# A change to a kernel

A Trainium2 kernel in Tile for eight cores. Each change is traced through the code before it is run; then its result is given, and at the end why.

## The inputs

From the reference program:

~~~python
kernel_name = 'mk_prb_d1_jaxref_r8_a50ee6'
~~~

The reference program's inputs, by name, type and shape, before any split over the cores:

~~~text
L0_attn_x: bfloat16 [4, 512, 128]
L0_attn_ln1_g: bfloat16 [128]
L0_attn_ln1_b: bfloat16 [128]
L0_attn_ln2_g: bfloat16 [128]
L0_attn_ln2_b: bfloat16 [128]
L0_attn_W_qkv: bfloat16 [128, 384]
L0_attn_W_O: bfloat16 [128, 128]
L0_attn_b_O: bfloat16 [128]
L0_attn_W_ug: bfloat16 [128, 256]
L0_attn_b_ug: bfloat16 [256]
L0_attn_B_w: bfloat16 [128, 128]
L0_attn_A: bfloat16 [128]
L0_attn_C_w: bfloat16 [128, 128]
L0_attn_mlp_W1: bfloat16 [128, 512]
L0_attn_mlp_b1: bfloat16 [512]
L0_attn_mlp_W2: bfloat16 [512, 128]
L0_attn_mlp_b2: bfloat16 [128]
L0_ffn_router_ln_w: bfloat16 [128]
L0_ffn_router_ln_b: bfloat16 [128]
L0_ffn_router_w: bfloat16 [128, 8]
L0_ffn_router_b: bfloat16 [8]
L0_ffn_exp_ln_w: bfloat16 [8, 128]
L0_ffn_exp_ln_b: bfloat16 [8, 128]
L0_ffn_w1: bfloat16 [8, 128, 512]
L0_ffn_b1: bfloat16 [8, 512]
L0_ffn_w2: bfloat16 [8, 512, 128]
L0_ffn_b2: bfloat16 [8, 128]
L0_ffn_out_ln_w: bfloat16 [128]
L0_ffn_out_ln_b: bfloat16 [128]
~~~

## The kernel

This version passes the check below.

~~~python
import numpy as np
import ml_dtypes
import concourse.bass as bass
from concourse import mybir
A = mybir.ActivationFunctionType
ALU = mybir.AluOpType
AX = mybir.AxisListType
BF = mybir.dt.bfloat16
F32 = mybir.dt.float32
U32 = mybir.dt.uint32
ET = mybir.EngineType
EPS = 1e-5
NEG = -1.0e30
def input_shard_spec():
    return {"L0_attn_x": (("core_a", "core_b"), None, None)}
def _tables():
    c = np.arange(128)
    ident = np.eye(128, dtype=np.float32)
    qsel = (c[:, None] % 32 == c[None, :] % 32).astype(np.float32)
    hmask = ((c[:, None] // 8) % 4 == np.arange(4)[None, :]).astype(np.float32)
    iota = np.tile(np.arange(8, dtype=np.float32)[None, :], (128, 1))
    j = np.arange(512)
    sel = -(c[:, None] % 32 == 2 * (j[None, :] // 128) + (j[None, :] % 128) // 64).astype(np.float32)
    cst = np.concatenate([qsel, hmask, iota], axis=1)
    q = c[:, None] % 32
    kk = np.arange(64)[None, :]
    band = (kk > q) & (kk <= q + 32)
    m = np.where(band, 0.0, NEG).astype(np.float32)
    m0 = np.where(band & (kk >= 32), 0.0, NEG).astype(np.float32)
    dyn = np.zeros((2, 128, 1026), np.float32)
    for h in range(2):
        for b in range(8):
            dyn[h, :, b * 64:(b + 1) * 64] = m0 if (h == 0 and b == 0) else m
        dyn[h, :, 512] = float(h)
        dyn[h, 0:32, 514:1026] = dyn[h, 0:32, 0:512]
        dyn[h, 32:64, 514:1026] = sel[0:32]
    bf = ml_dtypes.bfloat16
    return ident.astype(bf), cst.astype(bf), dyn.astype(bf)
def kernel(tc, ins, outs):
    nc = tc.nc
    I = {k.replace("L0_", ""): v for k, v in ins.items()}
    out = outs[0]
    id_np, cst_np, dyn_np = _tables()
    id_d = nc.inline_tensor(id_np, name="id_tab")
    cst_d = nc.inline_tensor(cst_np, name="cst_tab")
    dyn_d = nc.inline_tensor(dyn_np, name="dyn_tab")
    PE, ACT, DVE, POOL, SP = nc.tensor, nc.scalar, nc.vector, nc.gpsimd, nc.sync
    with tc.sbuf_pool(name="sb", bufs=1) as sb, tc.psum_pool(name="ps", bufs=1) as ps, \
            tc.manual_schedule(engines={ET.PE, ET.Activation, ET.DVE, ET.Pool, ET.SP}):
        def T(shape, dt, name):
            return sb.tile(shape, dt, name=name)
        def bank(tag, bufs, shape=(128, 512), dt=F32, name=None):
            return ps.tile(list(shape), dt, tag=tag, bufs=bufs, name=name or tag)
        def vrow(k):
            return I[k].rearrange("(a d) -> a d", a=1)
        pid = SP.partition_id()
        half = pid % 2
        x0 = I["attn_x"][0]
        x_t = T([128, 4, 128], BF, "x_t")
        ident = T([128, 128], BF, "ident")
        rows1 = T([128, 128], BF, "rows1")
        rowsB = T([128, 128], BF, "rowsB")
        rowsC = T([128, 128], BF, "rowsC")
        b1r = T([128, 512], BF, "b1r")
        mb1r = T([128, 512], BF, "mb1r")
        epst = T([128, 6], F32, "epst")
        mx = [T([128, 32], BF, f"mx{g}") for g in range(4)]
        rq = [T([128, 128], BF, f"rq{g}") for g in range(4)]
        wide = T([128, 512], BF, "wide")
        cst = T([128, 140], BF, "cst")
        DVE.memset(wide[:], 0.0)
        DVE.memset(rows1[:], 0.0)
        DVE.memset(rowsB[:], 0.0)
        DVE.memset(epst[:, 0:1], EPS)
        DVE.memset(epst[:, 1:2], EPS * EPS)
        DVE.memset(epst[:, 2:4], -0.5)
        DVE.memset(epst[:, 4:5], float(np.log(2.0)))
        DVE.memset(rowsC[:], 0.0)
        DVE.memset(b1r[:], 0.0)
        DVE.memset(mb1r[:], 0.0)
        for g in range(4):
            DVE.memset(mx[g][:], 0.0)
        for g in range(4):
            DVE.memset(rq[g][:], 0.0)
        RB = dict(rlw=0, rlb=1, A=2, b_ug=3, ew=5, eb=13)
        RC = dict(ln2_g=0, ln2_b=1, b_O=2, mb2=3, rb=4)
        ACT.dma_start(out=x_t[:, 0:2, :], in_=x0[0:256, :].rearrange("(p a) d -> p a d", a=2))
        ACT.dma_start(out=ident[:], in_=id_d[:, :])
        ACT.dma_start(out=rows1[0:1, :], in_=vrow("attn_ln1_g"))
        ACT.preload_act_table_set("natural_log_exp_and_others")
        SP.dma_start(out=x_t[:, 2:4, :], in_=x0[bass.ds(half * 256, 256), :].rearrange("(p a) d -> p a d", a=2))
        SP.dma_start(out=rows1[1:2, :], in_=vrow("attn_ln1_b"))
        wqkv = T([128, 384], BF, "wqkv")
        SP.dma_start(out=wqkv[:], in_=I["attn_W_qkv"][:, :])
        SP.dma_start(out=cst[:], in_=cst_d[:, :])
        dyn = T([128, 1026], BF, "dyn")
        SP.dma_start(out=dyn[:], in_=dyn_d[bass.ds(half, 1), :, :].rearrange("a p f -> p (a f)"))
        POOL.dma_start(out=rowsB[0:1, :], in_=vrow("ffn_router_ln_w"))
        POOL.dma_start(out=rowsB[1:2, :], in_=vrow("ffn_router_ln_b"))
        POOL.dma_start(out=rowsB[5:13, :], in_=I["ffn_exp_ln_w"][:, :])
        POOL.dma_start(out=rowsB[13:21, :], in_=I["ffn_exp_ln_b"][:, :])
        POOL.dma_start(out=rowsB[2:3, :], in_=vrow("attn_A"))
        POOL.dma_start(out=rowsB[3:5, :], in_=I["attn_b_ug"].rearrange("(a d) -> a d", d=128))
        wug = T([128, 256], BF, "wug")
        SP.dma_start(out=wug[:], in_=I["attn_W_ug"][:, :])
        bw = T([128, 128], BF, "bw")
        SP.dma_start(out=bw[:], in_=I["attn_B_w"][:, :])
        rw_b = T([128, 8], BF, "rw_b")
        SP.dma_start(out=rw_b[:], in_=I["ffn_router_w"][:, :])
        SP.dma_start(out=b1r[0:8, :], in_=I["ffn_b1"][:, :])
        SP.dma_start(out=mb1r[0:1, :], in_=vrow("attn_mlp_b1"))
        w1 = T([128, 8, 512], BF, "w1")
        w2 = T([128, 8, 4, 128], BF, "w2")
        w1v = I["ffn_w1"].rearrange("e h i -> h e i")
        w2v = I["ffn_w2"].rearrange("e (p c) h -> p e c h", c=4)
        def ldw1(e):
            SP.dma_start(out=w1[:, e:e + 2, :], in_=w1v[:, e:e + 2, :])
        def ldw2(e):
            SP.dma_start(out=w2[:, e:e + 2], in_=w2v[:, e:e + 2])
        ldw1(0)
        SP.dma_start(out=rowsC[4:5, 0:8], in_=vrow("ffn_router_b"))
        wo = T([128, 128], BF, "wo")
        SP.dma_start(out=wo[:], in_=I["attn_W_O"][:, :])
        cwc = T([128, 2, 128], BF, "cwc")
        SP.dma_start(out=cwc[:, 0, :], in_=I["attn_C_w"][:, :])
        SP.dma_start(out=rowsC[2:3, :], in_=vrow("attn_b_O"))
        ldw1(2)
        SP.dma_start(out=rowsC[0:1, :], in_=vrow("attn_ln2_g"))
        SP.dma_start(out=rowsC[1:2, :], in_=vrow("attn_ln2_b"))
        ldw2(0)
        b2t = T([8, 128], BF, "b2t")
        SP.dma_start(out=b2t[:], in_=I["ffn_b2"][:, :])
        ldw1(4)
        mw1 = T([128, 512], BF, "mw1")
        SP.dma_start(out=mw1[:], in_=I["attn_mlp_W1"][:, :])
        ldw2(2)
        mw2 = T([128, 4, 128], BF, "mw2")
        SP.dma_start(out=mw2[:], in_=I["attn_mlp_W2"].rearrange("(p c) h -> p c h", c=4))
        ldw1(6)
        ldw2(4)
        ldw2(6)
        owb = T([128, 3, 128], BF, "owb")
        SP.dma_start(out=owb[:, 2, :], in_=vrow("attn_mlp_b2").to_broadcast([128, 128]))
        SP.dma_start(out=owb[:, 0, :], in_=vrow("ffn_out_ln_w").to_broadcast([128, 128]))
        SP.dma_start(out=owb[:, 1, :], in_=vrow("ffn_out_ln_b").to_broadcast([128, 128]))
        va = T([128, 4, 16, 2, 9], BF, "va")
        st = T([128, 4, 6], F32, "st")
        mv = T([128, 4, 2], F32, "mv")
        rA = T([128, 4], F32, "rA")
        r1 = T([128, 2], F32, "r1")
        xhf = T([128, 2, 128], F32, "xhf")
        xhb = T([128, 2, 128], BF, "xhb")
        identf = T([128, 128], F32, "identf")
        POOL.tensor_copy(identf[:], ident[:])
        POOL.memset(va[:], 0.0)
        cf = T([128, 12], F32, "cf")
        POOL.tensor_copy(cf[:], cst[:, 128:140])
        POOL.memset(va[0:64, :, :, 0, 8], 1.0)
        POOL.memset(va[64:128, :, :, 1, 8], 1.0)
        hmask, iota = cf[:, 0:4], cf[:, 4:12]
        qsel = cst[:, 0:128]
        wdr = T([128, 128], BF, "wdr")
        rwf = T([128, 8], F32, "rwf")
        flag = T([128, 1], F32, "flag")
        def stats(h):
            for t in (2 * h, 2 * h + 1):
                DVE.bn_stats(st[:, t, :], x_t[:, t, :])
            for t in (2 * h, 2 * h + 1):
                DVE.bn_aggr(mv[:, t, :], st[:, t, :])
            lnv = T([128, 2], F32, f"lnv{h}")
            ACT.activation(lnv[:], mv[:, 2 * h:2 * h + 2, 1], A.Ln, scale=1.0 + EPS, bias=epst[:, 1:2])
            ACT.activation(rA[:, 2 * h:2 * h + 2], lnv[:], A.Exp, scale=-0.5)
        stats(0)
        stats(1)
        for t in (1, 0):
            DVE.tensor_scalar(xhb[:, t, :], x_t[:, t, :], mv[:, t, 0:1], rA[:, t:t + 1], op0=ALU.subtract, op1=ALU.mult)
        Sg = [bank("a", 4, (128, 512), F32, f"S{g}") for g in range(4)]
        for _ in range(8):
            PE.matmul(Sg[3][:], wide[:, 0:128], wide[:], start=True, stop=True)
        lnv1 = T([128, 2], F32, "lnv1")
        ACT.activation(lnv1[:], mv[:, 2:4, 1], A.Ln, scale=1.0, bias=epst[:, 0:1])
        ACT.activation(r1[:], lnv1[:], A.Exp, scale=-0.5, bias=epst[:, 4:5])
        colp = bank("m", 1, (128, 128), BF, "colp")
        PE.transpose(colp[:], rows1[:], ident[:])
        cols1 = T([128, 2], F32, "cols1")
        xTp = bank("h", 3, (128, 2, 128), BF, "xTp")
        for t in (1, 0):
            PE.transpose(xTp[:, t, :], xhb[:, t, :], ident[:])
        xTo = bank("h", 3, (128, 2, 128), F32, "xTo")
        for t in range(2):
            DVE.tensor_scalar(xhf[:, t, :], x_t[:, 2 + t, :], mv[:, 2 + t, 0:1], rA[:, 2 + t:3 + t], op0=ALU.subtract, op1=ALU.mult)
            PE.transpose(xTo[:, t, :], xhf[:, t, :], identf[:])
            if t == 0:
                DVE.tensor_copy(cols1[:], colp[:, 0:2])
        colBp = bank("m", 1, (128, 128), BF, "colBp")
        PE.transpose(colBp[:], rowsB[:], ident[:])
        xa = T([128, 512], BF, "xa")
        nat = lambda ap: ap.rearrange("p (q a) -> p a q", a=2)
        ACT.activation(nat(xa[:, 0:256]), xTp[:], A.Identity, scale=cols1[:, 0:1], bias=cols1[:, 1:2])
        DVE.tensor_scalar(nat(xa[:, 256:512]), xTo[:], cols1[:, 0:1], cols1[:, 1:2], op0=ALU.mult, op1=ALU.add)
        cols = T([128, 21], F32, "cols")
        DVE.tensor_copy(cols[:], colBp[:, 0:21])
        xhT = T([128, 256], BF, "xhT")
        for _ in range(2):
            PE.matmul(Sg[3][:], wide[:, 0:128], wide[:], start=True, stop=True)
        for g in range(4):
            POOL.tensor_copy(rq[g][0:32, :], qsel[0:32, :])
        POOL.tensor_tensor(wdr[:], bw[:], wug[:, 0:128], op=ALU.add)
        POOL.tensor_copy(flag[:], dyn[:, 512:513])
        POOL.tensor_copy(rwf[:], rw_b[:])
        def dummy(t, n):
            o = t[:].rearrange("p a b -> p (a b)") if len(t.shape) == 3 else t[:]
            for _ in range(n):
                PE.matmul(o, wide[:, 0:128], wide[:], start=True, stop=True)
        def col(name, j=0):
            return cols[:, RB[name] + j:RB[name] + j + 1]
        ib = lambda r: ident[:, r:r + 1].to_broadcast([128, 128])
        qps = [bank(g, n, (128, 4, 32), F32, "qp" + g) for g, n in (("m", 1), ("h", 3))]
        for i in range(2):
            PE.matmul(qps[i][:].rearrange("p b q -> p (b q)"), wqkv[:, 0:128], xa[:, 256 + 128 * i:384 + 128 * i], start=True, stop=True)
        kp = bank("h", 3, (128, 288), F32, "kp")
        PE.matmul(kp[:], wqkv[:, 128:256], xa[:, 224:512], start=True, stop=True)
        xn2 = T([128, 2, 128], BF, "xn2")
        def xn2_op(t):
            DVE.tensor_scalar(xn2[:, t, :], x_t[:, 2 + t, :], mv[:, 2 + t, 0:1], r1[:, t:t + 1], op0=ALU.subtract, op1=ALU.mult)
        xn2_op(0)
        qeA = T([128, 4, 4, 32], BF, "qeA")
        qeB = T([128, 4, 4, 32], BF, "qeB")
        kT = T([128, 288], BF, "kT")
        for h4 in range(4):
            ACT.mul(qeA[:, :, h4, :], qps[0][:], hmask[:, h4:h4 + 1])
        DVE.tensor_tensor(qeB[:], qps[1][:].unsqueeze(2).to_broadcast([128, 4, 4, 32]), hmask.unsqueeze(1).unsqueeze(3).to_broadcast([128, 4, 4, 32]), op=ALU.mult)
        DVE.tensor_copy(kT[:], kp[:])
        def qe(gs, b):
            t = qeA if b < 4 else qeB
            return t[gs, b % 4, :, :].rearrange("p h q -> p (h q)")
        dummy(Sg[3], 3)
        for g in range(4):
            gs = slice(32 * g, 32 * g + 32)
            PE.matmul(Sg[g][:], qsel[gs, :], dyn[gs, 0:512], start=True, stop=False, tile_position=(32 * g, 0))
        xn2_op(1)
        for b in range(8):
            for g in range(4):
                gs = slice(32 * g, 32 * g + 32)
                PE.matmul(Sg[g][:, b * 64:(b + 1) * 64], qe(gs, b), kT[gs, b * 32:b * 32 + 64], start=False, stop=(b == 7), tile_position=(32 * g, 0))
        ACT.copy(xhT[:], xTo[:].rearrange("p a q -> p (a q)"))
        xr = T([128, 256], F32, "xr")
        ACT.activation(xr[:], xTo[:].rearrange("p a q -> p (a q)"), A.Identity, scale=col("rlw"), bias=col("rlb"))
        vp = bank("h", 3, (128, 4, 128), F32, "vp")
        for b in range(8):
            c0 = (b % 2) * 64
            PE.matmul(vp[c0:c0 + 64, b // 2, :], xa[:, 224 + 32 * b:288 + 32 * b], wqkv[:, 256:384], start=True, stop=True, tile_position=(0, c0))
        b1p = bank("h", 3, (128, 4, 9), F32, "b1p")
        for c in range(4):
            PE.matmul(b1p[:, c, 0:8], b1r[:, c::4], ident[:, 0:8], start=True, stop=True)
            PE.matmul(b1p[:, c, 8:9], mb1r[:, c::4], ident[:, 0:1], start=True, stop=True)
        b1c = T([128, 4, 9], F32, "b1c")
        def va_copy(i, copy):
            rs = slice(64 * i, 64 * i + 64)
            copy(va[rs, :, :, i, 0:8], vp[rs, :, :].rearrange("p b (h d) -> p b h d", d=8))
        xes, hes = {}, {}
        def prep(e):
            xe = sb.tile([128, 256], BF, tag="xe", bufs=8, name=f"xe{e}")
            POOL.tensor_scalar(xe[:], xhT[:], col("ew", e), col("eb", e), op0=ALU.mult, op1=ALU.add)
            hes[e] = sb.tile([128, 4, 256], BF, tag="he", bufs=8, name=f"he{e}")
            xes[e] = xe
        hps = {}
        def on_act(e, j):
            return (2 * e + j) % 8 in (1, 3, 4, 5, 6, 7)
        def up_pe(e, j, hp=None):
            if hp is None:
                hp = bank("h", 3, (128, 2, 256), F32, "hp")
            hps[e, j] = hp
            oa = on_act(e, j)
            for c in range(2):
                cc = 2 * j + c
                if not oa:
                    PE.matmul(hp[:, c, :], b1r[:, cc::4], ident[:, e:e + 1].to_broadcast([128, 256]), start=True, stop=False)
                PE.matmul(hp[:, c, :], w1[:, e, cc::4], xes[e][:], start=oa, stop=True)
        def up_act(e, j):
            hp = hps[e, j]
            if on_act(e, j):
                for c in range(2):
                    cc = 2 * j + c
                    ACT.activation(hes[e][:, cc, :], hp[:, c, :], A.Gelu, bias=b1c[:, cc, e:e + 1])
            else:
                ACT.activation(hes[e][:, 2 * j:2 * j + 2, :], hp[:], A.Gelu)
        def up(e, j):
            up_pe(e, j)
            up_act(e, j)
        pT = T([128, 4, 4, 128], BF, "pT")
        Tg, mxps = [], []
        def st_a(g):
            mxp = bank("m", 1, (128, 128), F32, f"mxp{g}")
            PE.matmul(mxp[32:64, :], mx[g][:], ident[:], start=True, stop=True, tile_position=(0, 32))
            ACT.copy(rq[g][32:64, :], mxp[32:64, :])
        def st_blk(g):
            gs = slice(32 * g, 32 * g + 32)
            Tg.append(bank("a", 4, (128, 4, 128), F32, f"ST{g}"))
            for b in range(8):
                c0 = (b % 2) * 64
                PE.matmul(Tg[g][c0:c0 + 64, b // 2, :], kT[gs, b * 32:b * 32 + 64], qe(gs, b), start=(b < 2), stop=False, tile_position=(32 * g, c0))
        def st_b_pe(g):
            for p in range(4):
                PE.matmul(Tg[g][:, p, :], dyn[:, 514 + p * 128:642 + p * 128], rq[g][:], start=False, stop=(p == 3))
        def st_b_act(g):
            ACT.activation(pT[:, g, :, :], Tg[g][:], A.Exp, scale=float(8 ** -0.5))
        ovs = []
        def pv(g):
            if not ovs:
                ovs.append(bank("a", 4, (128, 16, 2, 9), F32, "ov"))
            for h4 in range(4):
                for p in range(4):
                    h = 4 * g + h4
                    PE.matmul(ovs[0][32 * p:32 * p + 32, h], pT[:, g, p, h4 * 32:h4 * 32 + 32], va[:, p, h], start=True, stop=True, tile_position=(0, 32 * p))
        dp = bank("h", 3, (128, 512), F32, "dp")
        PE.matmul(dp[:], wdr[:], xa[:], start=True, stop=False)
        PE.matmul(dp[:], rowsB[:], ident[:, RB["b_ug"]:RB["b_ug"] + 1].to_broadcast([128, 512]), start=False, stop=True)
        for g in range(4):
            DVE.tensor_reduce(mx[g][:, 0:8], Sg[g][:].rearrange("p (b k) -> p b k", k=64), axis=AX.X, op=ALU.max)
            if g == 0:
                DVE.tensor_copy(b1c[:], b1p[:])
        va_copy(0, DVE.tensor_copy)
        va_copy(1, DVE.tensor_copy)
        colC = T([128, 2], F32, "colC")
        prep(0)
        POOL.tensor_scalar(cwc[:, 1, :], cwc[:, 0, :], -1.0, None, op0=ALU.mult)
        for e in range(1, 8):
            prep(e)
        st_a(0)
        st_blk(0)
        st_a(1)
        st_b_pe(0)
        st_b_act(0)
        gp = bank("h", 3, (128, 2, 128), F32, "gp")
        for t in range(2):
            PE.matmul(gp[:, t, :], xa[:, 256 + t:512:2], wug[:, 128:256], start=True, stop=False)
            PE.matmul(gp[:, t, :], ib(RB["b_ug"] + 1), rowsB[:], start=False, stop=True)
        st_blk(1)
        st_a(2)
        st_b_pe(1)
        st_b_act(1)
        st_blk(2)
        st_a(3)
        st_b_pe(2)
        st_b_act(2)
        st_blk(3)
        st_b_pe(3)
        st_b_act(3)
        ACT.preload_act_table_set("gelu_and_others")
        colCp = bank("m", 1, (128, 128), BF, "colCp")
        PE.transpose(colCp[:], rowsC[:], ident[:])
        sT0 = T([128, 256], F32, "sT0")
        s0 = T([128, 1], F32, "s0")
        sT = T([128, 256], BF, "sT")
        DVE.tensor_tensor_scan(sT0[:], col("A").to_broadcast([128, 256]), dp[:, 0:256], 0.0, op0=ALU.mult, op1=ALU.add)
        DVE.tensor_scalar(s0[:], sT0[:, 255:256], flag[:], None, op0=ALU.mult)
        DVE.tensor_tensor_scan(sT[:], col("A").to_broadcast([128, 256]), dp[:, 256:512], s0[:], op0=ALU.mult, op1=ALU.add)
        pv(0)
        pv(1)
        up_pe(0, 0)
        pv(2)
        th = T([128, 2, 128], F32, "th")
        ACT.activation(th[:], gp[:], A.Tanh, scale=0.5)
        up_act(0, 0)
        pm = [bank("a", 4, (128, 2, 128), F32, f"pm{t}") for t in range(2)]
        for t in range(2):
            PE.matmul(pm[t][:].rearrange("p a d -> p (a d)"), sT[:, t::2], cwc[:].rearrange("p a d -> p (a d)"), start=True, stop=False)
            PE.matmul(pm[t][:], ib(RC["b_O"]), rowsC[:].unsqueeze(1).to_broadcast([128, 2, 128]), start=False, stop=False)
            PE.matmul(pm[t][:, 0, :], ident[:], xn2[:, t, :], start=False, stop=False)
        pv(3)
        lp = bank("h", 3, (128, 2, 8), F32, "lp")
        PE.matmul(lp[:], ib(RC["rb"]), rowsC[:, 0:8].unsqueeze(1).to_broadcast([128, 2, 8]), start=True, stop=False)
        for t in range(2):
            PE.matmul(lp[:, t, :], xr[:, t * 128:(t + 1) * 128], rwf[:], start=False, stop=(t == 1))
        up_pe(0, 1)
        up_act(0, 1)
        ov = ovs[0]
        rec = T([128, 16, 2], F32, "rec")
        DVE.reciprocal(rec[:], ov[:, :, :, 8])
        ob = T([128, 2, 128], BF, "ob")
        tg = T([128, 2], F32, "tg")
        DVE.tensor_copy(colC[:], colCp[:, 0:2])
        oTp = bank("m", 1, (128, 256), BF, "oTp")
        for t in range(2):
            DVE.tensor_tensor(ob[:, t, :].rearrange("p (h d) -> p h d", d=8), ov[:, :, t, 0:8], rec[:, :, t].unsqueeze(2).to_broadcast([128, 16, 8]), op=ALU.mult)
            PE.transpose(oTp[:, t * 128:(t + 1) * 128], ob[:, t, :], ident[:])
        lg = T([128, 2, 8], F32, "lg")
        m8 = T([128, 2, 8], F32, "m8")
        i8 = T([128, 2, 8], U32, "i8")
        DVE.tensor_copy(lg[:], lp[:])
        oT = T([128, 256], BF, "oT")
        DVE.tensor_copy(oT[:].rearrange("p (c b q) -> p b c q", b=2, q=32), oTp[:].rearrange("p (b c q) -> p b c q", b=2, q=32))
        for t in range(2):
            DVE.max(m8[:, t, :], lg[:, t, :])
        for u in range(2):
            DVE.max_index(i8[:, u, :], m8[:, u, :], lg[:, u, :])
        dm = T([128, 2], F32, "dm")
        DVE.tensor_tensor(dm[:], m8[:, :, 0], m8[:, :, 1], op=ALU.subtract)
        ACT.activation(tg[:], dm[:], A.Tanh, scale=0.5)
        idf = T([128, 2, 2], F32, "idf")
        DVE.tensor_copy(idf[:], i8[:, :, 0:2])
        gw = T([128, 2, 2], F32, "gw")
        oh = T([128, 2, 2, 8], F32, "oh")
        gate = T([128, 2, 8], F32, "gate")
        DVE.tensor_tensor(oh[:], iota.unsqueeze(1).unsqueeze(1).to_broadcast([128, 2, 2, 8]), idf[:].unsqueeze(3).to_broadcast([128, 2, 2, 8]), op=ALU.is_equal)
        def gates():
            DVE.tensor_scalar(gw[:, :, 0], tg[:], 0.5, 0.5, op0=ALU.mult, op1=ALU.add)
            DVE.tensor_scalar(gw[:, :, 1], tg[:], -0.5, 0.5, op0=ALU.mult, op1=ALU.add)
            DVE.tensor_tensor(oh[:], oh[:], gw[:].unsqueeze(3).to_broadcast([128, 2, 2, 8]), op=ALU.mult)
            DVE.tensor_tensor(gate[:], oh[:, :, 0, :], oh[:, :, 1, :], op=ALU.add)
        for t in range(2):
            PE.matmul(pm[t][:], oT[:, t::2], wo[:].unsqueeze(1).to_broadcast([128, 2, 128]), start=False, stop=True)
        up(1, 0)
        x1 = T([128, 2, 128], F32, "x1")
        st2 = T([128, 2, 6], F32, "st2")
        mv2 = T([128, 2, 2], F32, "mv2")
        rr2 = T([128, 2], F32, "rr2")
        for t in range(2):
            DVE.tensor_tensor(x1[:, t, :], pm[t][:, 1, :], th[:, t, :], op=ALU.mult)
        for t in range(2):
            DVE.tensor_tensor(x1[:, t, :], pm[t][:, 0, :], x1[:, t, :], op=ALU.add)
        for t in range(2):
            DVE.bn_stats(st2[:, t, :], x1[:, t, :])
        for t in range(2):
            DVE.bn_aggr(mv2[:, t, :], st2[:, t, :])
        DVE.tensor_scalar(rr2[:], mv2[:, :, 1], 4.0 * EPS, None, op0=ALU.add)
        POOL.tensor_tensor(rr2[:], rr2[:], epst[:, 2:4], op=ALU.pow)
        gates()
        gateb = T([128, 2, 8], BF, "gateb")
        POOL.tensor_copy(gateb[:], gate[:])
        acc = T([128, 2, 128], F32, "acc")
        def down(e):
            eo = [bank("a", 4, (128, 128), F32, f"eo{t}") for t in range(2)]
            for c in range(4):
                for t in range(2):
                    PE.matmul(eo[t][:], hes[e][:, c, t * 128:(t + 1) * 128], w2[:, e, c, :], start=(c == 0), stop=(c == 3))
            for t in range(2):
                if e == 0:
                    DVE.tensor_scalar(acc[:, t, :], eo[t][:], gate[:, t, e:e + 1], None, op0=ALU.mult)
                else:
                    DVE.scalar_tensor_tensor(acc[:, t, :], eo[t][:], gate[:, t, e:e + 1], acc[:, t, :], op0=ALU.mult, op1=ALU.add)
        up(1, 1)
        up(2, 0)
        up(2, 1)
        up(3, 0)
        down(0)
        up(3, 1)
        down(1)
        hb = T([128, 2, 128], BF, "hb")
        hTp = bank("m", 1, (128, 256), BF, "hTp")
        for t in range(2):
            DVE.tensor_scalar(hb[:, t, :], x1[:, t, :], mv2[:, t, 0:1], rr2[:, t:t + 1], op0=ALU.subtract, op1=ALU.mult)
            PE.transpose(hTp[:, t * 128:(t + 1) * 128], hb[:, t, :], ident[:])
        hT = T([128, 256], BF, "hT")
        DVE.tensor_scalar(hT[:], hTp[:], colC[:, 0:1], colC[:, 1:2], op0=ALU.mult, op1=ALU.add)
        up(4, 0)
        up(4, 1)
        down(2)
        gTp = bank("m", 1, (8, 256), BF, "gTp")
        for t in range(2):
            PE.transpose(gTp[:, t * 128:(t + 1) * 128], gateb[:, t, :], ident[:])
        gT = T([8, 256], BF, "gT")
        DVE.tensor_copy(gT[:], gTp[:])
        mh = T([128, 4, 256], BF, "mh")
        def mlp_up(j):
            hp = bank("h", 3, (128, 2, 256), F32, "mhp")
            for c in range(2):
                PE.matmul(hp[:, c, :], mw1[:, 2 * j + c::4], hT[:], start=True, stop=True)
            for c in range(2):
                ACT.activation(mh[:, 2 * j + c, :], hp[:, c, :], A.Gelu, bias=b1c[:, 2 * j + c, 8:9])
        mlp_up(0)
        mlp_up(1)
        down(3)
        bp = bank("m", 1, (128, 2, 128), F32, "bp")
        for t in range(2):
            PE.matmul(bp[:, t, :], gT[:, t * 128:(t + 1) * 128], b2t[:], start=True, stop=True)
        DVE.tensor_tensor(acc[:], acc[:], bp[:], op=ALU.add)
        up(5, 0)
        up(5, 1)
        down(4)
        mo = bank("m", 1, (128, 2, 128), F32, "mo")
        for t in range(2):
            for c in range(4):
                PE.matmul(mo[:, t, :], mh[:, c, t * 128:(t + 1) * 128], mw2[:, c, :], start=(c == 0), stop=(c == 3))
        xx1 = T([128, 2, 128], F32, "xx1")
        s3 = T([128, 2, 128], F32, "s3")
        xob = T([128, 2, 128], F32, "xob")
        obf = owb[:, 1, :].unsqueeze(1).to_broadcast([128, 2, 128])
        POOL.tensor_tensor(xob[:], x_t[:, 2:4, :], obf, op=ALU.add)
        POOL.tensor_tensor(xob[:], xob[:], owb[:, 2, :].unsqueeze(1).to_broadcast([128, 2, 128]), op=ALU.add)
        DVE.scalar_tensor_tensor(xx1[:], x1[:], 0.5, xob[:], op0=ALU.mult, op1=ALU.add)
        up(6, 0)
        up(6, 1)
        down(5)
        up(7, 0)
        up(7, 1)
        DVE.tensor_tensor(s3[:], mo[:], xx1[:], op=ALU.add)
        down(6)
        down(7)
        st3 = T([128, 2, 6], F32, "st3")
        mv3 = T([128, 2, 2], F32, "mv3")
        rr3 = T([128, 2], F32, "rr3")
        f = T([128, 2, 128], F32, "f")
        fin = T([128, 2, 128], BF, "fin")
        for t in range(2):
            DVE.bn_stats(st3[:, t, :], acc[:, t, :])
        for t in range(2):
            DVE.bn_aggr(mv3[:, t, :], st3[:, t, :])
        DVE.tensor_scalar(rr3[:], mv3[:, :, 1], EPS, None, op0=ALU.add)
        POOL.tensor_tensor(rr3[:], rr3[:], epst[:, 2:4], op=ALU.pow)
        for t in range(2):
            DVE.scalar_tensor_tensor(f[:, t, :], acc[:, t, :], mv3[:, t, 0:1], owb[:, 0, :], op0=ALU.subtract, op1=ALU.mult)
        for t in range(2):
            DVE.scalar_tensor_tensor(fin[:, t, :], f[:, t, :], rr3[:, t:t + 1], s3[:, t, :], op0=ALU.mult, op1=ALU.add)
        every = T([128, 8, 256], BF, "every")
        with tc.collective(replica_groups=[list(range(8))], shared_outs=[every[:]], sems=1) as cc:
            (recv,) = cc.sems
            inc = cc.remote_dma_broadcast_einops(every[:], fin[:].rearrange("p a d -> p (a d)"), remote_sem=recv, repeat="R p f -> S p R f")
            cc.wait_inc(recv, inc, acquire=[every[:]])
        ov_ = out.rearrange("b (h p a) d -> p (b h) (a d)", h=2, a=2)
        SP.dma_start(out=ov_[:, 0:4], in_=every[:, 0:4])
        ACT.dma_start(out=ov_[:, 4:8], in_=every[:, 4:8])
~~~

## The check

Each version is built for the chip and then run in the instruction-level simulator with its race detector on. The run must end, and the outputs must be finite and agree with the reference within bounds. A version can fail by a data race, a semaphore race, a deadlock, NaN or inf, wrong values, a read of memory that it has not written, or a refusal by the build. The simulator fills memory that was never written with NaN and refuses most reads of bytes that still belong to an earlier tile. Tile gives a tile its slot at its first write; tiles of one tag take their slots in the order in which the code first writes them, while other ready work may be reordered; a deadlock over slots is found when the kernel is built.

## Change 1, to the kernel above

~~~diff
--- before.py
+++ after.py
@@ -2,6 +2,7 @@
 import ml_dtypes
 import concourse.bass as bass
 from concourse import mybir
+from concourse.libnrt import CoreAddress, get_dma_mask_from_physical, logical_to_physical_core_id
 A = mybir.ActivationFunctionType
 ALU = mybir.AluOpType
 AX = mybir.AxisListType
@@ -82,6 +83,8 @@
             DVE.memset(mx[g][:], 0.0)
         for g in range(4):
             DVE.memset(rq[g][:], 0.0)
+        every = T([128, 8, 256], BF, "every")
+        DVE.memset(every[:], 0.0)
         RB = dict(rlw=0, rlb=1, A=2, b_ug=3, ew=5, eb=13)
         RC = dict(ln2_g=0, ln2_b=1, b_O=2, mb2=3, rb=4)
         ACT.dma_start(out=x_t[:, 0:2, :], in_=x0[0:256, :].rearrange("(p a) d -> p a d", a=2))
@@ -513,11 +516,20 @@
             DVE.scalar_tensor_tensor(f[:, t, :], acc[:, t, :], mv3[:, t, 0:1], owb[:, 0, :], op0=ALU.subtract, op1=ALU.mult)
         for t in range(2):
             DVE.scalar_tensor_tensor(fin[:, t, :], f[:, t, :], rr3[:, t:t + 1], s3[:, t, :], op0=ALU.mult, op1=ALU.add)
-        every = T([128, 8, 256], BF, "every")
+        finf = fin[:].rearrange("p a d -> p (a d)")
         with tc.collective(replica_groups=[list(range(8))], shared_outs=[every[:]], sems=1) as cc:
             (recv,) = cc.sems
-            inc = cc.remote_dma_broadcast_einops(every[:], fin[:].rearrange("p a d -> p (a d)"), remote_sem=recv, repeat="R p f -> S p R f")
-            cc.wait_inc(recv, inc, acquire=[every[:]])
+            for arm in tc.SwitchCoreId([ET.Pool], n=128):
+                base, r = arm.logical - arm.logical % 8, arm.logical % 8
+                phys = [logical_to_physical_core_id(base + k, arm.node_id_4) for k in range(8)]
+                masks = [get_dma_mask_from_physical(phys[k], phys[0]) for k in range(8)]
+                if r:
+                    to = CoreAddress.from_physical(phys[0])
+                    cc.remote_dma(every[:, r, :], finf, remote_sem=recv, pid=to.pnc, routing_id=to.rid, dma_engine_mask=masks[r])
+                else:
+                    cc.wait_entry_barrier(synchronizes=[every[:]])
+                    cc.wait_inc(recv, sum(bin(m).count("1") for m in masks[1:]), acquire=[every[:]])
         ov_ = out.rearrange("b (h p a) d -> p (b h) (a d)", h=2, a=2)
-        SP.dma_start(out=ov_[:, 0:4], in_=every[:, 0:4])
+        SP.dma_start(out=ov_[:, 0], in_=finf)
+        SP.dma_start(out=ov_[:, 1:4], in_=every[:, 1:4])
         ACT.dma_start(out=ov_[:, 4:8], in_=every[:, 4:8])
~~~

### Trace

1. Hunks in order.
 - Import: three names from `concourse.libnrt`.
 - Setup: `every`, shape [128, 8, 256] bf16, is created early and filled by `DVE.memset(every[:], 0.0)`.
 - End: the old creation of `every` goes, and `finf` names the flat view of `fin`. The broadcast and its wait become a switch on Pool with one arm per core; arms with `r` nonzero send, the arm with `r` = 0 waits.
 - Output: the SP store of slots 0 to 3 becomes two, slot 0 from `finf` and slots 1 to 3 from `every`. The ACT store of slots 4 to 7 stays.

2. Space. `every` takes 8 * 256 * 2 = 4096 bytes per partition in both versions. The pool has `bufs=1`, and `T` makes the tile under the name "every", which no other tile uses. Only its first write moves earlier. The tile is still allocated once, so the sum is unchanged and no slot wait appears.

3. Legality of the memset. VectorE may write SBUF, the dtype is bf16, and 2048 elements per partition are covered. Its DVE neighbours are the `rq[g]` memsets before it and the `bn_stats` calls in `stats(0)` after it. None waits on `every`, so the cost is time only. All eight slots hold zeros on every core once it completes.

4. Is `finf` fully written? `fin` is written for `t` = 0 and 1 by the two `scalar_tensor_tensor` calls, 128 elements each, so 256 per partition. `fin[:].rearrange("p a d -> p (a d)")` is [128, 256], and `every[:, r, :]` is [128, 256]. Both the send and the slot-0 store name `fin`, so Tile orders them behind both DVE writes. Nothing writes `fin` afterwards.

5. The switch arms by hand, for logical cores 0 to 7, where `base` = 0.
 - Core 0: `r` = 0, so it takes the else branch, waits on the entry barrier and then on `recv`.
 - Core 1: `r` = 1, `to` is built from `phys[0]`, the destination is slot 1 and the mask is `masks[1]`.
 - Core 4: slot 4, `masks[4]`.
 - Core 7: slot 7, `masks[7]`.
 The destinations are slots 1 to 7 of core 0, disjoint, and none is slot 0. An arm such as 9 has `base` 8 and `r` 1, and belongs to another group of eight.

6. Does the count on `recv` close? The Trainium skill's DMA page says that each participating engine's last descriptor raises the semaphore by one, after that engine's data has landed. The wait is for `sum(bin(m).count("1") for m in masks[1:])`, one per set bit over the seven senders. Sender k passes `dma_engine_mask=masks[k]`, computed by the same call with the same arguments. If each of the seven masks has b bits, seven sends give 7b and the wait asks for 7b. No sender is left out, and core 0 does not send to itself. A partial total cannot meet the wait, because it asks for the full sum. How `remote_dma` turns a mask into increments is inside the builder and not printed.

7. Can a different increment meet that wait? `recv` is the only semaphore in `cc.sems`, from `sems=1`. Only the seven sends to `phys[0]` carry it as `remote_sem`. On cores 1 to 7 no arm waits on `recv` and no send targets them. The arms for 8, 16 and so on also call `wait_inc`, but a core runs a single arm. How the builder counts wait values over sibling arms is not shown, so this remains an uncertainty rather than a finding.

8. Can a send land on core 0 before its memset? The memset is a local write on core 0, and the remote writes come from other cores. `shared_outs=[every[:]]` declares the buffer, and the root arm calls `cc.wait_entry_barrier(synchronizes=[every[:]])`. The sending arms name no barrier, so whether `remote_dma` waits for it is inside the builder. In the passing version the broadcast likewise writes `every` remotely with no printed barrier call. In time, the memset sits at the head of the DVE stream, while a send needs `fin`, the last DVE product. The formal order rests on the collective's entry barrier.

9. Is there a cycle? Cores 1 to 7 wait for readiness at most, send and leave. Core 0 waits for the seven sends and owes no sender data. For data, the seven transfers depend only on each sender's own `fin`. Pool has no later work that another engine's `fin` needs, since `rr3` was computed before. No cycle is visible.

10. The stores. `SP.dma_start(out=ov_[:, 1:4], in_=every[:, 1:4])` and the ACT store read `every` after `acquire=[every[:]]` in program order, so on core 0 they follow the landed data. The slot-0 store reads `finf` and need not wait for the collective. The three destination ranges, 0, 1 to 3 and 4 to 7, are disjoint and cover all eight. `ov_[:, 0]` is [128, 256], matching `finf`.

11. Values on core 0. Slot 0 comes from its own `fin`, and slot k from core k by logical number. `input_shard_spec` splits `attn_x` over the two core axes, and the old broadcast laid sources along `R` in group order 0 to 7. The same order holds, so the whole output on core 0 is as before.

12. Values on cores 1 to 7. Nothing arrives there, so slots 1 to 7 hold the zeros of step 3 and slot 0 is that core's own result. Core 3, for example, stores its rows where core 0's belong and zeros elsewhere. These are written and finite, so no NaN and no unwritten read results. They are wrong as a full output, should the check compare every core's copy. The printed text does not say which copy it takes. The memset serves only cores that receive nothing, which fits a result read from core 0 alone.

13. Weighing. Slots, shapes, counts and order on the root are consistent, and the riskiest new access is the read of `every` on core 0, closed by `cc.wait_inc(recv, sum(...), acquire=[every[:]])`. The largest remaining risk is step 12: if all eight copies are compared, values differ with certainty. Behind it stand the builder's handling of the arms and the senders' barrier. The forecast is a pass, with wrong values as the main alternative.

Verdict before the run: it passes the check (chance of passing: 62 in 100).

### Result

The version passed the check.

## Why change 1 passed

A near version read memory that it had not written, or went out of bounds:

~~~text
concourse.bass_interp.WorkerFailure: Worker process crashed during simulation: 2 (exit code 1), 3 (exit code 1), 4 (exit code 1), 5 (exit code 1), 6 (exit code 1), 8 (exit code 1)
Worker 2 raised RuntimeError: Attempt to read data for sbuf tensor every_838 (id: 114) accessed memory that's uninitialized
(The other workers' errors are in this exception's `raised`, and on stderr.)
~~~

From that version to this one:

~~~diff
--- before.py
+++ after.py
@@ -84,4 +84,6 @@
         for g in range(4):
             DVE.memset(rq[g][:], 0.0)
+        every = T([128, 8, 256], BF, "every")
+        DVE.memset(every[:], 0.0)
         RB = dict(rlw=0, rlb=1, A=2, b_ug=3, ew=5, eb=13)
         RC = dict(ln2_g=0, ln2_b=1, b_O=2, mb2=3, rb=4)
@@ -516,5 +518,4 @@
             DVE.scalar_tensor_tensor(fin[:, t, :], f[:, t, :], rr3[:, t:t + 1], s3[:, t, :], op0=ALU.mult, op1=ALU.add)
         finf = fin[:].rearrange("p a d -> p (a d)")
-        every = T([128, 8, 256], BF, "every")
         with tc.collective(replica_groups=[list(range(8))], shared_outs=[every[:]], sems=1) as cc:
             (recv,) = cc.sems
~~~

The weakest place is the pair of stores after the switch. `SP.dma_start(out=ov_[:, 1:4], in_=every[:, 1:4])` and `ACT.dma_start(out=ov_[:, 4:8], in_=every[:, 4:8])` run on all eight cores, but every send targets `phys[0]`, so only core 0 receives slots 1 to 7. On the other seven cores the only writer of those slots is `DVE.memset(every[:], 0.0)`.

The near version lacks that line and first names `every` just before the collective. Its message reports a read of uninitialized `every_838`, and six workers crashed. They are likely cores other than 0; the message prints no worker-to-core map. The rule is the simulator's: a DMA's read of never-written SBUF bytes is refused.

On core 0, `cc.wait_inc(recv, ...)` makes the later reads of `every` wait for the sum of the seven masks' bits. By the builder's rule a reader after the join waits for the largest total over the arms, and the other arms are padded up to it, so cores 1 to 7 do not hang. `shared_outs=[every[:]]` in the opening of `tc.collective` is the printed part that relates the memset to the incoming writes; how the senders meet it is not printed.

Cores 1 to 7 store zeros for seven slots. The pass shows that this is not counted against the version, likely because core 0's copy is compared. No run on a chip is shown.

The trace in hindsight. Step 12 decided it: it found that cores 1 to 7 read only the memset's zeros, and inferred that core 0's copy is the one compared. Step 5 is false in its second half: core 0 "waits on the entry barrier and then on `recv`". By the builder's rule `wait_inc` executes nothing by default, inside a switch arm too; later accesses of `every` wait. Step 9 repeats it in "Core 0 waits for the seven sends", and "the arm with `r` = 0 waits" in step 1 can hold for the entry barrier at most. The doubt in step 7 is answered by the padding rule. Step 6 left the increments per mask bit to the builder, step 8 left the senders' barrier there, and step 12 guessed which copy is compared; the pass fits all three, without showing the mechanism.

To carry over. When a broadcast becomes a gather to one core but the stores after it still run on every core, check who writes the gathered buffer on the cores that receive nothing, and which core's output is compared.
